# A change to a kernel

A Trainium2 kernel in raw Bass. Each change is traced through the code before it is run; then its result is given, and at the end why.

## The inputs

From the reference program:

~~~python
kernel_name = 'mk_gnn_preln_d2_gnn_r32_069f83'
~~~

The reference program's inputs, by name, type and shape:

~~~text
x: float32 [3125, 256]
src: int32 [50000]
dst: int32 [50000]
edge_type_16: int32 [50000]
edge_weight1: float32 [50000, 1]
L0_gnn_W_pool: float32 [256, 256]
L0_gnn_b_pool: float32 [256]
L0_gnn_W_self: float32 [256, 256]
L0_gnn_b_self: float32 [256]
L0_gnn_W_neigh: float32 [256, 256]
L0_gnn_b_neigh: float32 [256]
L1_gnn_task_embedding: float32 [256]
L1_gnn_edge_emb: float32 [16, 256]
L1_gnn_msg_W: float32 [256, 256]
L1_gnn_msg_b: float32 [256]
L1_gnn_att_W1: float32 [1024, 256]
L1_gnn_att_b1: float32 [256]
L1_gnn_att_W2: float32 [256, 1]
L1_gnn_att_b2: float32 [1]
L1_gnn_edge_scale: float32 []
L1_gnn_ma_W1: float32 [256, 512]
L1_gnn_ma_b1: float32 [512]
L1_gnn_ma_W2: float32 [512, 512]
L1_gnn_ma_b2: float32 [512]
L1_gnn_up_W1: float32 [512, 256]
L1_gnn_up_b1: float32 [256]
L1_gnn_up_W2: float32 [256, 256]
L1_gnn_up_b2: float32 [256]
L1_gnn_ua_W1: float32 [256, 512]
L1_gnn_ua_b1: float32 [512]
L1_gnn_ua_W2: float32 [512, 512]
L1_gnn_ua_b2: float32 [512]
L1_gnn_ln_g: float32 [256]
L1_gnn_ln_b: float32 [256]
~~~

## The kernel

This version passes the check below. Parts that the changes do not touch are left out, as marked.

~~~python
import concourse.bass as bass
from concourse import mybir
from contextlib import ExitStack
from itertools import count
def gnn_two_layers(nc, A, out):
    fp32, bf16, i32 = mybir.dt.float32, mybir.dt.bfloat16, mybir.dt.int32
    ALU, ACT, AX = mybir.AluOpType, mybir.ActivationFunctionType, mybir.AxisListType
    P = 128
    N, D = A["x"].shape
    E = A["src"].shape[0]
    TY = A["L1_gnn_edge_emb"].shape[0]
    WIN = P - TY
    NT = -(-N // WIN)
    LAST = N - (NT - 1) * WIN
    GN = 4
    NG = NT // GN
    assert NG * GN == NT and D == 2 * P
# ... lines 18 to 36 stand in the diff
    CH = -(-E // P)
    CL = E - (P - 1) * CH
# ... lines 39 to 42 left out
    GJ = 4
    NGJ = -(-CH // GJ)
# ... lines 45 to 53 stand in the diff
    hp_d = nc.dram_tensor("hp_d", [NT * WIN, D], fp32, kind="Internal").ap()
    pm_d = nc.dram_tensor("pm_d", [NT * WIN, 2 * D], fp32, kind="Internal").ap()
    hb_d = nc.dram_tensor("hb_d", [NT * WIN, D], fp32, kind="Internal").ap()
    def bc(ap2, m):
        p, n = ap2.shape
        return ap2.rearrange("p (a n) -> p a n", a=1).to_broadcast([p, m, n])
    def bi(ap2, m):
        p, n = ap2.shape
        return ap2.rearrange("p (n a) -> p n a", a=1).to_broadcast([p, n, m])
# ... lines 63 to 65 left out
    with top:
        def sbt(name, shape, dt, ctx=top):
            return ctx.enter_context(nc.sbuf_tensor(name, shape, dt))
        ps = top.enter_context(nc.psum_tensor("ps", [P, 8 * 512], fp32))
        x = sbt("x_sb", [WIN, NT * D], fp32)
        acc = sbt("acc", [P, NT * AW], fp32)
        ident = sbt("ident", [P, P], fp32)
        iof = sbt("iof", [P, P], fp32)
        pcol = sbt("pcol", [P, 1], fp32)
        srcs = sbt("srcs", [P, NGR * SG], i32)
        edgef = sbt("edgef", [P, NGR * 2 * SG], fp32)
        wins = sbt("wins", [1, SLOTS], i32)
# ... lines 78 to 85 left out
        halves = sbt("halves", [P, 2 * GW], bf16)
# ... lines 87 to 94 left out
        c2 = sbt("c2", [P, 2], fp32)
        upw2 = sbt("upw2", [P, 2 * D], fp32)
# ... lines 97 to 103 stand in the diff
        chain_w = sbt("chain_w", [P, CH], fp32, chains)
        chain_next = sbt("chain_next", [P, 1], i32, chains)
        chain_prev = sbt("chain_prev", [P, 1], i32, chains)
# ... lines 107 to 112 left out
        with b1:
            def s(name, shape, dt):
                return sbt(name, shape, dt, b1)
# ... lines 116 to 122 left out
            io_i = s("io_i", [P, P], i32)
            pc_i = s("pc_i", [P, 1], i32)
# ... lines 125 to 137 left out
            pads_set = sem("pads_set")
# ... lines 139 to 162 left out
            def load_x(eng, i):
# ... lines 164 to 166 left out
                else:
# ... lines 168 to 172 left out
                    eng.dma_start(x3[whole:LAST, NT - 1, :], A["x"][(NT - 1) * WIN + whole:N, :]).then_inc(x_in[i], 16)
# ... lines 174 to 178 left out
            def _(eng):
                for i in range(0, NG, 2):
                    load_x(eng, i)
                eng.wait_ge(pads_set, 1)
                most = (P - 1) * CH
                w1 = A["edge_weight1"].rearrange("e o -> (e o)")
                for t, a in ((chain_src, A["src"]), (chain_w, w1), (chain_dst, A["dst"])):
# ... lines 186 to 188 left out
                    eng.dma_start(t[P - 1:P, 0:CL], a[most:E].rearrange("(p e) -> p e", p=1)).then_inc(chain_in, 16)
# ... lines 190 to 239 left out
            def _(eng):
                eng.memset(ident[:, :], 0.0).then_inc(id_set, 1)
                eng.wait_ge(id_set, 1)
                eng.affine_select(out=ident[:, :], in_=ident[:, :], compare_op=ALU.not_equal, fill=1.0,
                                  base=0, pattern=[[-1, P]], channel_multiplier=1).then_inc(id_set, 1)
                eng.iota(io_i[:, :], [[1, P]], base=0, channel_multiplier=0).then_inc(io_set, 1)
                eng.iota(pc_i[:, :], [[0, 1]], base=0, channel_multiplier=1).then_inc(io_set, 1)
# ... lines 247 to 282 left out
            def _(eng):
# ... lines 284 to 288 left out
                eng.memset(chain_prev[:, :], -1).then_inc(pads_set, 1)
# ... lines 290 to 295 left out
                eng.tensor_scalar(wrap[:, :], pcol[:, :], float(WIN), float(-WIN), ALU.is_ge, ALU.mult).then_inc(io_read, 1)
# ... lines 297 to 309 left out
                def scales(i):
# ... lines 311 to 314 left out
                    eng.scalar_tensor_tensor(out=nb[:, g], in0=mv3[:, g, 0], scalar=-1.0, in1=rs[:, g],
                                             op0=ALU.mult, op1=ALU.mult).then_inc(nb_ready, 1)
                stats(0)
                stats(1)
                for i in range(NG + 2):
# ... lines 320 to 323 left out
                    if i >= 2:
# ... lines 325 to 329 left out
                        for n, (k0, k1) in enumerate(halves_of(o)):
                            eng.wait_ge(mm_ready, o + n + 1)
                            eng.tensor_tensor(hpb[o % 2][:, k0 * D:k1 * D].rearrange("p (k d) -> p k d", k=k1 - k0),
                                              bank(4 + 2 * (o % 2), 2)[0:WIN, k0 * D:k1 * D].rearrange("p (k d) -> p k d", k=k1 - k0),
                                              bc(bpool[:, :], k1 - k0), ALU.add).then_inc(evac, 1)
# ... lines 335 to 352 left out
        SMALL = [after_nt + D + 2 * NT]
        for cols_of in (D, D, NT * 6, NT * 2, NT, NT, NT, SG):
            SMALL.append(SMALL[-1] + cols_of)
        assert SMALL[-1] <= NT * AW and SMALL[0] <= 13 * ROW
        w0 = acc[0:NGR, SMALL[-2]:SMALL[-1]]
# ... lines 358 to 360 left out
        def node_rows(eng, i, to):
            for k in range(GN):
                t = i * GN + k
                eng.indirect_dma_start(to[:, k * D:(k + 1) * D], None, hist_d[:, :] if i else hist_d[0:P * CH + 1, :],
                                       bass.IndirectOffsetOnAxis(ap=end_i[:, t:t + 1], axis=0)).then_inc(ngot[i % 4], 16)
        b2 = ExitStack()
        with b2:
            def s(name, shape, dt):
                return sbt(name, shape, dt, b2)
# ... lines 370 to 372 left out
            def sem2(name):
                second_sems.append(nc.alloc_semaphore(name))
                return second_sems[-1]
# ... lines 376 to 381 left out
            part_i = s("part_i", [P, CH], i32)
# ... lines 383 to 400 left out
            run_i = s("run_i", [P, 1], i32)
            first_end = s("first_end", [P, 1], i32)
            tied = up[:, 2560:2560 + GN * WIN]
            link = s("link", [P, P], fp32)
            run = s("run", [P, 2 * (P + 1)], fp32)
# ... lines 406 to 424 stand in the diff
            cum = s("cum", [NGR, NT], fp32)
            wf = s("wf", [NGR, SG], fp32)
# ... lines 427 to 435 stand in the diff
            maw1, maw2, uaw1, uaw2 = (acc[:, a * D:b * D] for a, b in ((0, 4), (4, 12), (12, 16), (16, 24)))
# ... lines 437 to 456 left out
            turned = sem2("turned")
# ... lines 458 to 460 left out
            io_set2 = sem2("io_set2")
# ... lines 462 to 466 left out
            mm_ready = sem2("mm_ready2")
# ... lines 468 to 482 stand in the diff
            flds_ready = sem2("flds_ready")
# ... lines 484 to 504 left out
            EVEN = NGR // 16 * 16
# ... lines 506 to 535 left out
            def cols_in(eng, t, name, sem):
                with nc.allow_non_contiguous_dma(reason="vectors of a few hundred elements as columns"):
# ... lines 538 to 542 left out
            def _(eng):
# ... lines 544 to 548 left out
                eng.wait_ge(pads_set, 1)
                main = ER // 16 * 16
                for f, name in ((1, "dst"), (0, "src"), (2, "edge_type_16")):
                    to = nat_ii[:, f * ROW:(f + 1) * ROW]
                    eng.dma_start(to[0:main, :], A[name][0:main * ROW].rearrange("(p e) -> p e", e=ROW)).then_inc(edges_in, 16)
                    for r in range(main, ER):
                        n = min(ROW, E - r * ROW)
                        eng.dma_start(to[r:r + 1, 0:n], A[name][r * ROW:r * ROW + n].rearrange("(p e) -> p e", p=1)).then_inc(edges_in, 16)
# ... lines 557 to 563 left out
                for q in range(NHJ):
# ... lines 565 to 568 left out
                    if q == 2:
                        eng.wait_ge(link_out, 32)
                        eng.dma_start(link[:, :], prow(link_d, P)).then_inc(link_in, 16)
# ... lines 572 to 589 stand in the diff
                        eng.dma_start(w2b[:, :], prow(A["L1_gnn_att_W2"].rearrange("d o -> (d o)"), P)).then_inc(late_in, 16)
                        eng.dma_start(b2c[:, :], prow(A["L1_gnn_att_b2"], P)).then_inc(late_in, 16)
# ... lines 592 to 595 left out
                        rows_of(eng, msgw, "L1_gnn_msg_W", params_in)
                        eng.dma_start(ab1, prow(A["L1_gnn_att_b1"], TY)).then_inc(rows_in, 16)
# ... lines 598 to 604 stand in the diff
            @block.gpsimd
            def _(eng):
                numbers = sorted(old.num for old in first_sems)
                assert numbers == list(range(numbers[0], numbers[-1] + 1))
                eng.sem_clear(range(numbers[0], numbers[-1] + 1))
                for q in range(NGJ):
                    if q >= RINGG:
                        eng.wait_ge(gw_ready, (q - RINGG + 1) * GJ)
                    for j in range(q * GJ, min(CH, (q + 1) * GJ)):
                        eng.indirect_dma_start(row_at(j), None, hp_d[:, :],
# ... lines 615 to 621 stand in the diff
                eng.wait_ge(link_out, 32)
                eng.wait_ge(ends_out, 1)
# ... lines 624 to 626 left out
                eng.indirect_dma_start(mend, None, hist_d[0:P * CH + 1, :],
                                       bass.IndirectOffsetOnAxis(ap=first_end[:, 0:1], axis=0)).then_inc(mend_in, 16)
# ... lines 629 to 669 left out
            def _(eng):
# ... lines 671 to 699 left out
                def window_starts():
                    eng.wait_ge(cnt_ready, NT)
                    eng.matmul(bank(0)[0:NGR, P:P + NT + 1], ones[0:ER, 0:NGR], cnt[:, :], start=True, stop=True).then_inc(starts_ready, 1)
# ... lines 703 to 764 left out
                for j in range(CH):
# ... lines 766 to 773 left out
                    if j == J_TURN:
                        eng.wait_ge(want_ready, 1)
# ... lines 776 to 796 left out
                for _ in range(14):
                    eng.matmul(bank(2)[:, 0:P], ident[:, :], ident[:, :], start=True, stop=True)
                eng.wait_ge(stepped, CH)
                for hf in range(2):
                    ins = eng.transpose(bank(4)[:, hf * P:(hf + 1) * P], state_at(CH - 1)[:, hf * P:(hf + 1) * P], ident[:, :])
                ins.then_inc(turned, 1)
                eng.wait_ge(ran, 2)
                for hf in range(2):
                    ins = eng.transpose(bank(5)[:, hf * P:(hf + 1) * P], run[:, hf * (P + 1):hf * (P + 1) + P], ident[:, :])
# ... lines 806 to 808 left out
            def _(eng):
                step = count(1)
                def after(ins):
                    ins.then_inc(prep, 1)
                    eng.wait_ge(prep, next(step))
# ... lines 814 to 823 left out
                after(eng.tensor_scalar(smask[:, 1:CH], off[:, 0:CH - 1], -NEG, None, ALU.mult))
                eng.tensor_tensor(edge[:, 2:3], own[:, 0:1], edge[:, 0:1], ALU.is_equal)
                eng.tensor_tensor(edge[:, 3:4], own[:, 0:1], own[:, CH - 1:CH], ALU.is_equal)
                after(eng.tensor_scalar(edge[:, 4:5], edge[:, 10:11], -1.0, 1.0, ALU.mult, ALU.add))
                eng.tensor_tensor(edge[:, 5:6], edge[:, 2:3], edge[:, 3:4], ALU.mult)
                after(eng.tensor_tensor(edge[:, 7:8], edge[:, 3:4], edge[:, 4:5], ALU.mult))
                eng.tensor_scalar(edge[:, 6:7], edge[:, 5:6], -1.0, NEG, ALU.add, ALU.mult).then_inc(link_set, 1)
                after(eng.tensor_scalar(edge[:, 7:8], edge[:, 7:8], -1.0, 1.0, ALU.mult, ALU.add))
                after(eng.tensor_tensor(edge[:, 8:9], edge[:, 7:8], edge[:, 2:3], ALU.mult))
# ... lines 833 to 839 left out
                    eng.scalar_tensor_tensor(out=state_at(j), in0=state_at(j - 1) if j else first_state[:, :],
                                             scalar=smask[:, j:j + 1], in1=weighted_at(j), op0=ALU.add, op1=ALU.max).then_inc(stepped, 1)
# ... lines 842 to 855 stand in the diff
                        after(eng.tensor_copy(part_i[:, :], quo[:, :]))
                    if part == 1:
                        after(eng.tensor_copy(quo[:, :], part_i[:, :]))
                        after(eng.scalar_tensor_tensor(out=low[:, :], in0=quo[:, :], scalar=float(-WIN), in1=own[:, :],
                                                       op0=ALU.mult, op1=ALU.add))
                    if part == 2:
                        after(eng.tensor_scalar(off[:, :], low[:, :], 0.0, None, ALU.is_lt))
                        after(eng.tensor_tensor(quo[:, :], quo[:, :], off[:, :], ALU.subtract))
                    if part == 3:
                        after(eng.tensor_scalar(off[:, :], low[:, :], float(WIN), None, ALU.is_ge))
                        after(eng.tensor_tensor(quo[:, :], quo[:, :], off[:, :], ALU.add))
                    if part == 4:
                        after(eng.scalar_tensor_tensor(out=low[:, :], in0=quo[:, :], scalar=float(-WIN), in1=own[:, :],
                                                       op0=ALU.mult, op1=ALU.add))
                        eng.tensor_copy(edge[:, 9:10], quo[:, 0:1])
                        eng.wait_ge(wT_ready, 1)
                        after(eng.tensor_copy(iop, iof[:, :]))
# ... lines 873 to 884 stand in the diff
                    eng.tensor_scalar(junk[0:ER, :], nat_f, float(w * WIN), 0.0,
# ... lines 886 to 902 stand in the diff
                        after(eng.tensor_tensor_scan(cum[:, :], nsl[:, :], zero[:, :], 0.0, ALU.add, ALU.add))
                    if part == 2:
                        for k in range(SG):
                            eng.tensor_scalar(junk[0:NGR, k * NT:(k + 1) * NT], cum[:, :], jf[:, k:k + 1], 0.0, ALU.is_le, ALU.add,
                                              accum_out=wf[:, k:k + 1])
                            ins = eng.scalar_tensor_tensor(out=junk[0:NGR, 128 + k * NT:128 + (k + 1) * NT], in0=cum[:, :],
                                                           scalar=jf[:, k:k + 1], in1=nsl[:, :], op0=ALU.is_le, op1=ALU.mult,
                                                           accum_out=cp[:, k:k + 1])
                        after(ins)
# ... lines 912 to 927 stand in the diff
                        eng.wait_ge(starts_ready, 1)
                    if q >= RINGB:
                        eng.wait_ge(hot_used, q - RINGB + 1)
                    jj = slice(q * BJ, q * BJ + n)
                    eng.tensor_tensor(node_hot[r][:, 0:n * WIN].rearrange("p (k c) -> p k c", k=n), bc(iop[:, 0:WIN], n),
                                      bi(low[:, jj], WIN), ALU.is_equal)
                    eng.tensor_tensor(win_hot[r][:, 0:n * NT].rearrange("p (k c) -> p k c", k=n), bc(iop[:, 0:NT], n),
                                      bi(quo[:, jj], NT), ALU.is_equal).then_inc(hot_made, 1)
                def weights(part):
# ... lines 937 to 943 left out
                    if part == 1:
                        eng.wait_ge(gain_ready, 2)
                        after(eng.tensor_scalar(gain[:, :], gain[:, :], 0.5, 1.0, ALU.mult, ALU.add))
                        eng.tensor_tensor(v3[:, :], gain[:, 0:2], gain[:, 2:4], ALU.mult)
                        ins = eng.tensor_tensor(c1[:, :], msgb, gain[:, 0:2], ALU.mult)
                        after(ins)
                        after(eng.tensor_tensor(c1[:, :], c1[:, :], v2[:, 2:4], ALU.add))
                        after(eng.tensor_tensor(c1[:, :], c1[:, :], gain[:, 2:4], ALU.mult))
                        for k in range(2):
                            ins = eng.tensor_copy(c1B[:, k * TY:(k + 1) * TY], c1[:, k:k + 1].to_broadcast([P, TY]))
                        for k in range(2):
                            ins = eng.tensor_scalar(vw[:, k * D:(k + 1) * D], upw1[:, (2 + k) * D:(3 + k) * D], v3[:, k:k + 1], None, ALU.mult)
                        ins.then_inc(tv, 1)
                    if part == 2:
# ... lines 958 to 962 left out
                        after(eng.tensor_tensor(rres, rsb, rpart[:, 0:D], ALU.subtract))
                    if part == 3:
                        after(eng.tensor_copy(rpart[:, D:2 * D], rres))
                        after(eng.tensor_tensor(rres2, rres, rpart[:, D:2 * D], ALU.subtract))
# ... lines 967 to 973 left out
                        eng.tensor_copy(em[:, :], bank(5)[0:TY, 0:D]).then_inc(em_taken, 1)
# ... lines 975 to 981 stand in the diff
                    eng.tensor_scalar(tied_n[:, :], tied_w[:, :], edge[:, 11:12], None, ALU.mult)
                    after(eng.scalar_tensor_tensor(out=edge[:, 13:14], in0=edge[:, 11:12], scalar=float(CH), in1=edge[:, 12:13],
                                                   op0=ALU.mult, op1=ALU.add))
                    eng.tensor_scalar(first_end[:, :], edge[:, 13:14], float(-(CH + 1)), None, ALU.add)
                def ends(part):
# ... lines 987 to 989 left out
                    if part == 1:
# ... lines 991 to 993 left out
                        eng.tensor_scalar(keep, end_0[:, 0:GN], -1.0, NEG, ALU.add, ALU.mult)
                        after(eng.tensor_copy(end_t[:, :], bank(0)[0:WIN, NT:2 * NT]))
                        after(eng.tensor_tensor_scan(end_f[:, :], end_t[:, :], zeros_n[:, :], 0.0, ALU.add, ALU.add))
                        after(eng.tensor_tensor(end_f[:, :], end_f[:, :], end_t[:, :], ALU.subtract))
                        after(eng.tensor_tensor(end_f[:, :], bank(0)[0:WIN, 0:NT], end_f[:, :], ALU.add))
                    if part == 2:
                        eng.tensor_scalar(end_z[:, :], cnt_n[:, :], 0.0, None, ALU.is_equal)
                        after(eng.tensor_scalar(end_t[:, :], end_f[:, :], -1.0, float(P * CH + 1), ALU.mult, ALU.add))
                        after(eng.tensor_tensor(end_t[:, :], end_t[:, :], end_z[:, :], ALU.mult))
# ... lines 1003 to 1005 left out
                        after(eng.scalar_tensor_tensor(out=end_t[:, late], in0=bank(0)[0:WIN, 2 * NT + GN:3 * NT], scalar=float(P * CH),
                                                       in1=end_f[:, late], op0=ALU.add, op1=ALU.subtract))
                        after(eng.tensor_tensor(end_t[:, late], end_t[:, late], end_0[:, late], ALU.mult))
# ... lines 1009 to 1050 left out
                eng.wait_ge(turned, 1)
# ... lines 1052 to 1064 left out
        with b34:
            def s(name, shape, dt):
                return sbt(name, shape, dt, b34)
# ... lines 1068 to 1120 left out
            fld_step = sem("fld_step")
# ... lines 1122 to 1126 left out
            z_ready = sem("z_ready")
# ... lines 1128 to 1138 left out
            acc3 = acc[:, 0:NT * AW].rearrange("p (w c) -> p w c", c=AW)
            block = b34.enter_context(nc.Block())
            U0, US = 6, 7
            assert U0 + US * (NT // 2 - 1) + 1 < NGR
# ... lines 1143 to 1146 left out
            def slots_in(g):
                return min(SG, USED - g * SG)
            def gath3(r):
                return gath[r].rearrange("p (k c) -> p k c", k=SG)
            def node_rows_of(i):
# ... lines 1152 to 1164 stand in the diff
                return bank(2, 2) if i < QE else bank(2 * (i % 2), 2)
            def rows_by_k(t):
# ... lines 1167 to 1174 left out
            def _(eng):
# ... lines 1176 to 1181 left out
                for i in range(NG):
# ... lines 1183 to 1185 left out
                    for k0, k1 in pm_parts(i):
                        eng.wait_ge(pm_a, 2 * i + (k1 + 1) // 2)
                        eng.wait_ge(pm_v, 2 * i + k1 // 2)
                        rows = slice((i * GN + k0) * WIN, (i * GN + k1) * WIN)
# ... lines 1190 to 1202 stand in the diff
                        for d, t in ((node_row_d, row_n), (type_row_d, row_t)):
                            for g0, g1 in ((0, EVEN), (EVEN, NGR)):
                                eng.dma_start(d.rearrange("(g e) -> g e", g=NGR)[g0:g1, :], t[g0:g1, :]).then_inc(rows_out, 16)
                eng.wait_ge(rows_out, 64)
                eng.wait_ge(n_ready, NG)
                eng.dma_start(acc3[WIN:P, :, 0:D], bc(em[:, :], NT)).then_inc(em_in, 16)
                for n, g in enumerate(range(0, NGR, KG)):
                    if n >= 2:
                        eng.wait_ge(hot_ready, g - KG)
                    cols_n = (min(g + KG, NGR) - g) * GW
                    key_r = key[n % 2][:, 0:cols_n]
                    eng.dma_start(key_r[0:WIN, :], prow(node_row_d[g * GW:g * GW + cols_n], WIN)).then_inc(key_in[n % 2], 16)
                    eng.dma_start(key_r[WIN:P, :], prow(type_row_d[g * GW:g * GW + cols_n], TY)).then_inc(key_in[n % 2], 16)
# ... lines 1216 to 1220 left out
            def _(eng):
                def root(i):
                    g = slice(i * GN, (i + 1) * GN)
                    eng.wait_ge(var_ready, i + 1)
# ... lines 1225 to 1230 stand in the diff
                    if i + 2 < NG:
                        if i >= 2:
# ... lines 1233 to 1244 stand in the diff
                eng.memset(acc[0:WIN, :], 0.0).then_inc(acc_zero, 1)
                eng.wait_ge(n_turned, NG)
                eng.wait_ge(t_ready, NG)
                put_all(eng)
                eng.wait_ge(cols_taken, FLD)
                for g in range(NGR):
# ... lines 1251 to 1254 left out
                    for k in range(slots_in(g)):
                        eng.indirect_dma_start(gath3(g % RING)[:, k, 0:2 * D], None, pm_d[:, :],
                                               bass.IndirectOffsetOnAxis(ap=srcs[:, g * SG + k:g * SG + k + 1], axis=0))\
                           .then_inc(got[g % RING], 16)
            @block.tensor
            def _(eng):
# ... lines 1261 to 1265 left out
                def turn_n(i):
# ... lines 1267 to 1273 left out
                    for k in range(GN):
                        for hf in range(2):
                            ins = eng.transpose(bank(2, 2)[:, k * 256 + hf * WIN:k * 256 + (hf + 1) * WIN],
                                                node_rows_of(i)[:, k * D + hf * P:k * D + hf * P + P], ident[0:WIN, 0:WIN])
                    ins.then_inc(n_turned, 1)
                def neigh(i):
# ... lines 1280 to 1282 left out
                    for k in range(GN):
                        for hf in range(2):
                            at = (i * GN + k) * ACW0 + hf * WIN
                            ins = eng.matmul(bank(0, 2)[0:WIN, k * D:(k + 1) * D], acc[:, at:at + WIN],
                                             wn[:, hf * D:(hf + 1) * D], start=hf == 0, stop=hf == 1)
                    ins.then_inc(n_ready, 1)
                def turn_h(i):
# ... lines 1290 to 1293 left out
                    for k in range(GN):
                        for hf in range(2):
                            ins = eng.transpose(bank(4, 2)[:, k * 256 + hf * WIN:k * 256 + (hf + 1) * WIN],
                                                h[i % 2][:, k * D + hf * P:k * D + hf * P + P], ident[0:WIN, 0:WIN])
# ... lines 1298 to 1321 left out
                def turn_fields():
                    eng.wait_ge(n_put, NG)
                    eng.wait_ge(x1_ready, NG)
                    eng.wait_ge(flds_ready, 1)
# ... lines 1326 to 1332 stand in the diff
                        eng.matmul(bank(b)[:, 0:P], ident[:, :], ident[:, :], start=True, stop=True)
                choose()
# ... lines 1335 to 1349 left out
                eng.wait_ge(cols_taken, FLD)
# ... lines 1351 to 1355 left out
                def edge_step(g, r, n):
                    if has(g):
# ... lines 1358 to 1362 left out
                        eng.wait_ge(got[r], n * (16 * SG) + 16 * slots_in(g))
                        for k in range(slots_in(g)):
                            to = bank(2 * (g % 2), 2)[:, k * D:(k + 1) * D]
                            for part in range(3):
# ... lines 1367 to 1374 stand in the diff
                    if p is not None:
# ... lines 1376 to 1382 left out
                    if has(g - 2):
                        q = (g - 2) % RING
                        eng.wait_ge(place_ready, g - 1)
                        for k in range(slots_in(g - 2)):
# ... lines 1387 to 1396 left out
            def _(eng):
                def put_n(i):
                    eng.wait_ge(n_turned, i + 1)
                    eng.activation(acc[:, i * GN * ACW0:(i + 1) * GN * ACW0].rearrange("p (k c) -> p k c", k=GN),
# ... lines 1401 to 1435 left out
                eng.wait_ge(cols_ready, FLD)
# ... lines 1437 to 1443 left out
                def edge_step(g, r, n):
                    if has(g):
                        for half in range(2):
                            eng.wait_ge(z_ready, g * 2 + half + 1)
# ... lines 1448 to 1458 left out
                    if has(g - 1):
# ... lines 1460 to 1466 left out
                        for k in range(slots_in(g - 1)):
# ... lines 1468 to 1472 left out
            def _(eng):
# ... lines 1474 to 1500 left out
                def shifts(i):
                    g = slice(i * GN, (i + 1) * GN)
                    eng.wait_ge(rs_ready, i + 1)
                    eng.scalar_tensor_tensor(out=nb[:, g], in0=mv3[:, g, 0], scalar=-1.0, in1=rs[:, g],
                                             op0=ALU.mult, op1=ALU.mult).then_inc(nb_ready, 1)
# ... lines 1506 to 1510 left out
                def biases(i):
# ... lines 1512 to 1516 left out
                    eng.tensor_tensor(rows_by_k(hb[i % 2]), rows_by_k(h[i % 2]), bc(upb2, GN), ALU.add).then_inc(hb_ready, 1)
# ... lines 1518 to 1536 stand in the diff
                        src = bank(b)[:, 0:SG * NGR].rearrange("p (k g) -> p g k", k=SG)
                        to = srcs[:, :].rearrange("p (g k) -> p g k", k=SG) if f == 0 else edgef4[:, :, {2: 0, 1: 1}[f], :]
                        eng.tensor_copy(to, src).then_inc(cols_taken, 1)
                def q_residue(i):
                    wait(eng, q_low, i)
                    eng.wait_ge(q_hi, i + 1)
                    eng.tensor_tensor(qr3, rows_by_k(q_bank(i)[0:WIN, :]), qw3[0:WIN, i * GN:(i + 1) * GN, 0:D], ALU.subtract).then_inc(q_res, 1)
                def q_lowest(i):
                    eng.wait_ge(q_mid, i + 1)
                    win = slice(i * GN, (i + 1) * GN)
                    eng.tensor_tensor(qw3[0:WIN, win, 2 * D:3 * D], qr3, qw3[0:WIN, win, D:2 * D], ALU.subtract).then_inc(q_low, 1)
# ... lines 1548 to 1577 left out
                def match_keys(g):
                    n, at = g // KG, g % KG * GW
                    eng.wait_ge(key_in[n % 2], (n // 2 + 1) * 32)
                    eng.tensor_tensor(hot[g % 2], key[n % 2][:, at:at + GW], pnum.to_broadcast([P, GW]), ALU.is_equal).then_inc(hot_ready, 1)
                eng.wait_ge(pm_v, 2 * NG)
                eng.wait_ge(pm_a, 2 * NG)
                eng.tensor_copy(ramp, iof[:, :]).then_inc(ramp_set, 1)
# ... lines 1585 to 1587 left out
                def edge_step(g, r, n):
# ... lines 1589 to 1595 left out
                    if has(g):
                        e0 = g * (2 * SG)
                        eng.tensor_tensor(gath3(r)[:, :, 2 * D:SW], bc(ramp[:, 0:TY], SG), bi(edgef[:, e0:e0 + SG], TY), ALU.is_equal)
                        eng.tensor_tensor(place[r % 3][:, :].rearrange("p (k t) -> p k t", k=SG), bc(ramp[:, 0:WIN], SG),
                                          bi(edgef[:, e0 + SG:e0 + 2 * SG], WIN), ALU.is_equal).then_inc(match_ready, 1)
# ... lines 1601 to 1611 left out
        with b5:
            def s(name, shape, dt):
                return sbt(name, shape, dt, b5)
# ... lines 1615 to 1657 left out
            def _(eng):
# ... lines 1659 to 1673 left out
                eng.dma_start(out[full + whole:N, :], x3[whole:LAST, NT - 1, :]).then_inc(stored, 16)
# ... lines 1675 to 1763 left out
            def _(eng):
# ... lines 1765 to 1771 left out
                eng.tensor_tensor(a4, a4, bi(rd[:, :], TY), ALU.mult).then_inc(scaled, 1)
# ... lines 1773 to 1799 left out
                def shifts(i):
                    g = slice(i * GN, (i + 1) * GN)
                    eng.wait_ge(rs_ready, i + 1)
                    eng.scalar_tensor_tensor(out=nb[:, g], in0=mv3[:, g, 0], scalar=-1.0, in1=rs[:, g],
                                             op0=ALU.mult, op1=ALU.mult).then_inc(nb_ready, 1)
                def put(i):
                    for n, (k0, k1) in enumerate(parts[i]):
# ... lines 1807 to 1809 left out
                        eng.tensor_tensor(y3, y3, bc(lng[:, :], k1 - k0), ALU.mult).then_inc(gained, 1)
# ... lines 1811 to 1843 left out
~~~

## The check

Each version is built for the chip and then run in the instruction-level simulator with its race detector on. The run must end, and the outputs must be finite and agree with the reference within bounds. A version can fail by a data race, a semaphore race, a deadlock, NaN or inf, wrong values, a read of memory that it has not written, or a refusal by the build. The simulator fills memory that was never written with NaN and refuses most reads of bytes that still belong to an earlier tile.

## Change 1, to the kernel above

~~~diff
--- before.py
+++ after.py
@@ -18,19 +18,15 @@
     ROW = 512
     ER = -(-E // ROW)
     EL = E - (ER - 1) * ROW
-    BLK = 32
     FLD = 3
     SW = 2 * D + TY
     AW = D + TY
-    NB = ER * ROW // BLK
     SG = 4
-    RB = P // BLK
-    SLOTS = (E + NT * (BLK - 1 + P - 1)) // P
+    SLOTS = (E + NT * (P - 1)) // P
     USED = SLOTS
     NGR = -(-SLOTS // SG)
     SLOTS = NGR * SG
-    assert NGR <= P
-    RC = -(-SLOTS * RB // P)
+    assert NGR <= P and E + P <= ER * ROW
     NPAD = 4000.0
     NEG = 3.0e38
     GW = SG * P
@@ -45,9 +41,9 @@
     assert 0 < CL <= CH
     hist_d = nc.dram_tensor("hist_d", [P * CH + 1 + P, D], fp32, kind="Internal").ap()
     link_d = nc.dram_tensor("link_d", [P], fp32, kind="Internal").ap()
-    blocks_d = nc.dram_tensor("blocks_d", [NB + 1, FLD * BLK], fp32, kind="Internal").ap()
-    want_d = nc.dram_tensor("want_d", [RC * P], i32, kind="Internal").ap()
-    rec_d = nc.dram_tensor("rec_d", [RC * P, FLD * BLK], fp32, kind="Internal").ap()
+    fields_t = nc.dram_tensor("fields_d", [ER * ROW, FLD], fp32, kind="Internal")
+    fields_d = fields_t.ap()
+    slots_d = fields_d.rearrange("e (f a) -> (e f) a", a=1)
     win_d = nc.dram_tensor("win_d", [SLOTS], i32, kind="Internal").ap()
     node_row_d = nc.dram_tensor("node_row_d", [SLOTS * P], bf16, kind="Internal").ap()
     type_row_d = nc.dram_tensor("type_row_d", [SLOTS * P], bf16, kind="Internal").ap()
@@ -97,7 +93,7 @@
         w2b = sbt("w2b", [P, D], fp32)
         b2c = sbt("b2c", [P, 1], fp32)
         esc = sbt("esc", [P, 1], fp32)
-        want = sbt("want", [P, RC], i32)
+        want = sbt("want", [P, SG], i32)
         chains = ExitStack()
         chain_src = sbt("chain_src", [P, CH], i32, chains)
         chain_dst = sbt("chain_dst", [P, CH], i32, chains)
@@ -406,19 +402,12 @@
             hT = s2("hT_s", [P, GN * 2 * WIN], fp32)
             nat_ii = acc[0:ER, 0:3 * ROW].bitcast(i32)
             nat_f = acc[0:ER, 5 * ROW:6 * ROW]
-            blk = acc[0:ER, 8 * ROW:(8 + FLD) * ROW]
+            fld = acc[0:ER, 8 * ROW:(8 + FLD) * ROW]
             junk = acc[:, 13 * ROW:14 * ROW]
-            blk4 = blk.rearrange("p (b f e) -> p b f e", f=FLD, e=BLK)
-            padb = s("padb", [1, FLD * BLK], fp32)
             cnt = s("cnt", [ER, NT + 1], fp32)
             j_i = s("j_i", [NGR, SG], i32)
-            r_i = s("r_i", [NGR, SG * RB], i32)
             jf = s("jf", [NGR, SG], fp32)
-            rf = s("rf", [NGR, SG * RB], fp32)
             s_f = s("s_f", [NGR, NT + 1], fp32)
-            s_i = s("s_i", [NGR, NT + 1], i32)
-            fb_i = s("fb_i", [NGR, NT + 1], i32)
-            fb = s("fb", [NGR, NT + 1], fp32)
             nsl = s("nsl", [NGR, NT], fp32)
             nsl_i = s("nsl_i", [NGR, NT], i32)
             zero = s("zero", [NGR, NT], fp32)
@@ -427,9 +416,6 @@
             w_i = s("w_i", [NGR, SG], i32)
             cp = s("cp", [NGR, SG], fp32)
             sb0 = s("sb0", [NGR, SG], fp32)
-            wantf = s("wantf", [NGR, SG * RB], fp32)
-            want_i = s("want_i", [NGR, SG * RB], i32)
-            want_pad = s("want_pad", [1, RC * P - SLOTS * RB], i32)
             v1 = s("v1", [P, 8], fp32)
             v3 = s("v3", [P, 2], fp32)
             c1 = s("c1", [P, 2], fp32)
@@ -468,15 +454,13 @@
             x_added = sem2("x_added")
             pads_set = sem2("pads_set2")
             edges_in = sem2("edges_in")
-            blk_ready = sem2("blk_ready")
-            blk_out = sem2("blk_out")
+            fld_ready = sem2("fld_ready")
+            fld_out = sem2("fld_out")
             cnt_ready = sem2("cnt_ready")
             starts_ready = sem2("starts_ready")
             want_ready = sem2("want_ready")
             want_out = sem2("want_out")
             want_in = sem2("want_in")
-            recs_in = sem2("recs_in")
-            recs_out = sem2("recs_out")
             nat_in = sem2("nat_in")
             rows_ready = sem2("rows_ready")
             rows_out = sem2("rows_out")
@@ -572,18 +556,13 @@
                         rows_of(eng, attw[:, 0:8 * D], "L1_gnn_att_W1", attw_in)
                         rows_of(eng, upw1[:, :], "L1_gnn_up_W1", attw_in)
                     if q == 3:
-                        eng.wait_ge(blk_ready, 2)
-                        eng.dma_start(blocks_d[0:NB, :].rearrange("(p b) f -> p (b f)", p=ER), blk).then_inc(blk_out, 16)
-                        eng.dma_start(blocks_d[NB:NB + 1, :], padb[:, :]).then_inc(blk_out, 16)
+                        eng.wait_ge(fld_ready, 1)
+                        eng.dma_start(fields_d.rearrange("(p e) f -> p (e f)", p=ER), fld).then_inc(fld_out, 16)
                     if q == 12:
                         eng.wait_ge(want_ready, 1)
-                        eng.dma_start(want_d[0:SLOTS * RB].rearrange("(p c) -> p c", p=NGR), want_i[:, :]).then_inc(want_out, 16)
-                        eng.dma_start(want_d[SLOTS * RB:RC * P].rearrange("(p c) -> p c", p=1), want_pad[:, :]).then_inc(want_out, 16)
                         eng.dma_start(win_d.rearrange("(p c) -> p c", p=NGR), w_i[:, :]).then_inc(want_out, 16)
                     if q == 13:
-                        eng.wait_ge(want_out, 48)
-                        with nc.allow_non_contiguous_dma(reason="a small table of indices turned over"):
-                            eng.dma_start(want[:, :], want_d.rearrange("(c p) -> p c", p=P)).then_inc(want_in, 16)
+                        eng.wait_ge(want_out, 16)
                         eng.dma_start(wins[:, :], win_d.rearrange("(a c) -> a c", a=1)).then_inc(want_in, 16)
                     if q == 15:
                         rows_of(eng, upw2[:, :], "L1_gnn_up_W2", late_in)
@@ -598,7 +577,7 @@
                     if q == 28:
                         eng.wait_ge(cnt_ready, NT)
                         eng.wait_ge(want_ready, 1)
-                        eng.wait_ge(blk_out, 32)
+                        eng.wait_ge(fld_out, 16)
                         for t, name in ((maw1, "L1_gnn_ma_W1"), (uaw1, "L1_gnn_ua_W1"), (maw2, "L1_gnn_ma_W2"), (uaw2, "L1_gnn_ua_W2")):
                             rows_of(eng, t, name, task_in)
                 eng.wait_ge(late_in, 64)
@@ -615,7 +594,6 @@
                                                bass.IndirectOffsetOnAxis(ap=chain_src[:, j:j + 1], axis=0)).then_inc(got[q % RINGG], 16)
                     if q == 0:
                         eng.iota(j_i[:, :], [[1, SG]], base=0, channel_multiplier=SG).then_inc(io_set2, 1)
-                        eng.iota(r_i[:, :], [[0, SG], [1, RB]], base=0, channel_multiplier=0).then_inc(io_set2, 1)
                         eng.iota(run_i[:, :], [[0, 1]], base=1, channel_multiplier=1).then_inc(io_set2, 1)
                 for r in range(RINGH):
                     eng.wait_ge(saved[r], 16 * sum(len(stores(q)) for q in range(r, NHJ, RINGH)))
@@ -842,14 +820,12 @@
                 def set_pads():
                     n3 = nat_ii[:, :].rearrange("p (f e) -> p f e", f=FLD)
                     eng.memset(n3[:, 1, :], int(NPAD))
-                    eng.memset(n3[:, 0:3:2, :], 0).then_inc(pads_set, 1)
+                    eng.memset(n3[:, 2, :], 0)
+                    eng.tensor_scalar(n3[:, 0, :].rearrange("p (a e) -> p a e", e=P), bc(iof[0:ER, :], ROW // P), float(N // P), None,
+                                      ALU.mult).then_inc(pads_set, 1)
                     eng.memset(cnt[:, :], 0.0)
                     eng.memset(zero[:, :], 0.0)
                     eng.memset(zeros_n[:, :], 0.0)
-                    eng.tensor_scalar(padb[:, 0:BLK], iof[0:1, 0:BLK], 97.0, None, ALU.mult)
-                    eng.memset(padb[:, BLK:2 * BLK], NPAD)
-                    eng.memset(padb[:, 2 * BLK:3 * BLK], 0.0).then_inc(blk_ready, 1)
-                    eng.memset(want_pad[:, :], NB)
                 def split_nodes(part):
                     if part == 0:
                         after(eng.tensor_scalar(quo[:, :], own[:, :], 1.0 / WIN, 0.5 / WIN - 0.5, ALU.mult, ALU.add))
@@ -873,12 +849,8 @@
                 def fields():
                     eng.wait_ge(edges_in, 16 * 9)
                     ni = nat_ii[:, :].rearrange("p (f e) -> p f e", f=FLD)
-                    def be(ap):
-                        return ap.rearrange("p (b e) -> p b e", e=BLK)
                     after(eng.tensor_copy(nat_f, ni[:, 1, :]))
-                    eng.tensor_copy(blk4[:, :, 0, :], be(ni[:, 0, :]))
-                    eng.tensor_copy(blk4[:, :, 1, :], be(nat_f))
-                    eng.tensor_copy(blk4[:, :, 2, :], be(ni[:, 2, :])).then_inc(blk_ready, 1)
+                    eng.tensor_copy(fld.rearrange("p (e f) -> p f e", f=FLD), ni).then_inc(fld_ready, 1)
                 def count_window(w):
                     if w > 1:
                         eng.wait_ge(cnt_ready, w - 1)
@@ -886,17 +858,12 @@
                                       ALU.is_lt, ALU.add, accum_out=cnt[:, w:w + 1]).then_inc(cnt_ready, 1)
                 def slots(part):
                     if part == 0:
-                        eng.wait_ge(io_set2, 3)
+                        eng.wait_ge(io_set2, 2)
                         eng.tensor_copy(jf[:, :], j_i[:, :])
-                        after(eng.tensor_copy(rf[:, :], r_i[:, :]))
                         eng.wait_ge(starts_ready, 1)
                         after(eng.tensor_copy(s_f[:, :], bank(0)[0:NGR, P:P + NT + 1]))
-                        after(eng.tensor_copy(s_i[:, :], s_f[:, :]))
-                        after(eng.tensor_scalar(fb_i[:, :], s_i[:, :], BLK.bit_length() - 1, None, ALU.arith_shift_right))
-                        after(eng.tensor_copy(fb[:, :], fb_i[:, :]))
                     if part == 1:
-                        after(eng.scalar_tensor_tensor(out=nsl[:, :], in0=fb[:, 0:NT], scalar=float(-BLK), in1=s_f[:, 1:NT + 1],
-                                                       op0=ALU.mult, op1=ALU.add))
+                        after(eng.tensor_tensor(nsl[:, :], s_f[:, 1:NT + 1], s_f[:, 0:NT], ALU.subtract))
                         after(eng.tensor_scalar(nsl_i[:, :], nsl[:, :], float(P - 1), None, ALU.add))
                         after(eng.tensor_scalar(nsl_i[:, :], nsl_i[:, :], P.bit_length() - 1, None, ALU.arith_shift_right))
                         after(eng.tensor_copy(nsl[:, :], nsl_i[:, :]))
@@ -912,16 +879,14 @@
                     if part == 3:
                         for k in range(SG):
                             ins = eng.scalar_tensor_tensor(out=junk[0:NGR, 256 + k * (NT + 1):256 + (k + 1) * (NT + 1)], in0=iof[0:NGR, 0:NT + 1],
-                                                           scalar=wf[:, k:k + 1], in1=fb[:, :], op0=ALU.is_equal, op1=ALU.mult,
+                                                           scalar=wf[:, k:k + 1], in1=s_f[:, :], op0=ALU.is_equal, op1=ALU.mult,
                                                            accum_out=sb0[:, k:k + 1])
                         eng.tensor_scalar(w0, wf[:, :], float(WIN), None, ALU.mult).then_inc(w0_ready, 1)
                         eng.tensor_scalar(w_i[:, :], wf[:, :], float(NT - 1), None, ALU.min)
                         after(eng.tensor_tensor(cp[:, :], jf[:, :], cp[:, :], ALU.subtract))
-                        after(eng.scalar_tensor_tensor(out=sb0[:, :], in0=cp[:, :], scalar=float(RB), in1=sb0[:, :],
+                        after(eng.scalar_tensor_tensor(out=sb0[:, :], in0=cp[:, :], scalar=float(P), in1=sb0[:, :],
                                                        op0=ALU.mult, op1=ALU.add))
-                        after(eng.tensor_tensor(wantf[:, :].rearrange("p (k r) -> p k r", k=SG), bi(sb0[:, :], RB),
-                                                rf[:, :].rearrange("p (k r) -> p k r", k=SG), ALU.add))
-                        eng.tensor_scalar(want_i[:, :], wantf[:, :], float(NB), None, ALU.min).then_inc(want_ready, 1)
+                        eng.tensor_scalar(want[0:NGR, :], sb0[:, :], float(E), float(FLD), ALU.min, ALU.mult).then_inc(want_ready, 1)
                 def batch(q):
                     n, r = in_batch(q), q % RINGB
                     if q == 0:
@@ -975,7 +940,7 @@
                 def tie():
                     first = slice(0, 1)
                     eng.tensor_scalar(tied_b[:, :], iof[:, 0:WIN], low[:, first], None, ALU.is_equal)
-                    eng.wait_ge(io_set2, 3)
+                    eng.wait_ge(io_set2, 2)
                     eng.tensor_copy(edge[:, 11:12], run_i[:, :])
                     eng.tensor_scalar(off[:, :], own[:, :], own[:, first], 0.0, ALU.is_equal, ALU.add, accum_out=edge[:, 12:13])
                     after(eng.tensor_scalar(tied_w[:, :], iof[:, 0:NT], edge[:, 9:10], edge[:, 8:9], ALU.is_equal, ALU.mult))
@@ -1152,13 +1117,9 @@
                 return first_rows(i) if i < 2 else ngb[i % 2]
             QE = 3
             qf = qw[:, QE * GN * (3 * D):].bitcast(fp32)
-            per = SG * RB * FLD * BLK
-            o_nat, o_fld, o_row = RC * FLD * BLK, RC * FLD * BLK + per, RC * FLD * BLK + per + FLD * GW
-            recs = qf[:, 0:o_nat]
-            nat = qf[0:NGR, o_nat:o_fld]
-            nat4 = nat.rearrange("p (b f e) -> p b f e", f=FLD, e=BLK)
-            flds = qf[0:NGR, o_fld:o_row]
-            flds3 = flds.rearrange("p (f e) -> p f e", f=FLD)
+            o_row = GW * FLD
+            nat = qf[0:NGR, 0:o_row]
+            nat3 = nat.rearrange("p (e f) -> p e f", f=FLD)
             row_n, row_t = (qf[0:NGR, c:c + GW // 2].bitcast(bf16) for c in (o_row, o_row + GW // 2))
             REC_AT, FLD_AT, COL_AT = 2, 4, NG - 1
             def q_bank(i):
@@ -1190,13 +1151,7 @@
                         eng.dma_start(pm_d[rows, :].rearrange("(k p) d -> p k d", p=WIN), rows_by_k(pm[i % 2])[:, k0:k1, :])\
                            .then_inc(pm_out[i % 2], 16)
                     if i == REC_AT:
-                        eng.wait_ge(recs_in, 16 * RC)
-                        eng.dma_start(rec_d.rearrange("(c p) f -> p c f", p=P),
-                                      recs.rearrange("p (c f) -> p c f", c=RC)).then_inc(recs_out, 16)
-                        eng.wait_ge(recs_out, 16)
-                        groups = rec_d[0:SLOTS * RB, :].rearrange("(g b) f -> g (b f)", g=NGR)
-                        for g0, g1 in ((0, EVEN), (EVEN, NGR)):
-                            eng.dma_start(nat[g0:g1, :], groups[g0:g1, :]).then_inc(nat_in, 16)
+                        eng.wait_ge(nat_in, 16 * SG)
                         eng.dma_start(qw3[WIN:P, :, :], bc(rpart, NT)).then_inc(types_in, 16)
                     if i == FLD_AT:
                         eng.wait_ge(rows_ready, 2)
@@ -1225,6 +1180,11 @@
                     eng.tensor_tensor(rs[:, g], ve[:, g], power[:, 0:GN], ALU.pow).then_inc(rs_ready, 1)
                 eng.memset(power[:, :], -0.5).then_inc(power_set, 1)
                 eng.wait_ge(power_set, 1)
+                eng.wait_ge(fld_out, 16)
+                eng.wait_ge(want_ready, 1)
+                for k in range(SG):
+                    eng.indirect_dma_start(nat[:, k * P * FLD:(k + 1) * P * FLD], None, slots_d,
+                                           bass.IndirectOffsetOnAxis(ap=want[0:NGR, k:k + 1], axis=0)).then_inc(nat_in, 16)
                 eng.wait_ge(mend_out, 16)
                 node_rows(eng, 1, first_rows(1))
                 for i in range(NG):
@@ -1233,12 +1193,6 @@
                             eng.wait_ge(n_turned, i + 1)
                         node_rows(eng, i + 2, ngb[i % 2])
                     root(i)
-                    if i == 0:
-                        eng.wait_ge(want_in, 32)
-                        eng.wait_ge(blk_out, 32)
-                    for c in range(i * RC // (REC_AT + 1), (i + 1) * RC // (REC_AT + 1)) if i <= REC_AT else ():
-                        eng.indirect_dma_start(recs[:, c * FLD * BLK:(c + 1) * FLD * BLK], None, blocks_d[:, :],
-                                               bass.IndirectOffsetOnAxis(ap=want[:, c:c + 1], axis=0)).then_inc(recs_in, 16)
                 eng.wait_ge(n_ready, NG)
                 eng.wait_ge(hb_ready, NG)
                 eng.wait_ge(x_biased, NG)
@@ -1326,7 +1280,7 @@
                     for f, b in enumerate((2, 3, 0)):
                         for k in range(SG):
                             ins = eng.transpose(bank(b)[:, k * NGR:(k + 1) * NGR],
-                                                flds[:, f * GW + k * P:f * GW + (k + 1) * P], ident[0:NGR, 0:NGR])
+                                                nat3[:, k * P:(k + 1) * P, f], ident[0:NGR, 0:NGR])
                         ins.then_inc(cols_ready, 1)
                 def keep_warm(n, b=6):
                     for _ in range(n):
@@ -1367,8 +1321,8 @@
                                 eng.matmul(to, hot[g % 2][:, k * P:(k + 1) * P],
                                            qw[:, bass.ds(w[k] * (3 * D) + part * D, D)], start=part == 0, stop=False)
                             ins = eng.matmul(to, ident[:, :], gath3(r)[:, k, 0:D], start=False, stop=True)
-                            if slots_in(g) < SG:
-                                ins.then_inc(z_ready, 2)
+                            if k == slots_in(g) - 1:
+                                ins.then_inc(z_ready, 2 - k // 2)
                             elif k % 2 == 1:
                                 ins.then_inc(z_ready, 1)
                     p = pair_of(g)
@@ -1518,19 +1472,14 @@
                     xg = x3[:, i * GN:(i + 1) * GN, :]
                     eng.tensor_tensor(xg, xg, bc(lnb, GN), ALU.add).then_inc(x_biased, 1)
                 def slot_fields():
-                    e1 = flds3[:, 1, :]
+                    e1 = nat3[:, :, 1]
                     e1k = e1.rearrange("p (k e) -> p k e", k=SG)
-                    eng.wait_ge(nat_in, 32)
+                    eng.wait_ge(nat_in, 16 * SG)
                     eng.wait_ge(w0_ready, 1)
-                    eng.tensor_copy(e1.rearrange("p (b e) -> p b e", e=BLK), nat4[:, :, 1, :]).then_inc(fld_step, 1)
-                    for f in (0, 2):
-                        ins = eng.tensor_copy(flds3[:, f, :].rearrange("p (b e) -> p b e", e=BLK), nat4[:, :, f, :])
-                    ins.then_inc(fld_step, 1)
+                    eng.tensor_tensor(e1k, e1k, bi(w0, P), ALU.subtract).then_inc(fld_step, 1)
                     eng.wait_ge(fld_step, 1)
-                    eng.tensor_tensor(e1k, e1k, bi(w0, P), ALU.subtract).then_inc(fld_step, 1)
-                    eng.wait_ge(fld_step, 3)
                     eng.tensor_copy(row_n, e1).then_inc(flds_ready, 1)
-                    eng.tensor_copy(row_t, flds3[:, 2, :]).then_inc(rows_ready, 2)
+                    eng.tensor_copy(row_t, nat3[:, :, 2]).then_inc(rows_ready, 2)
                 def take_fields():
                     for f, b in enumerate((2, 3, 0)):
                         eng.wait_ge(cols_ready, f + 1)
~~~

### Trace

1. Hunks in order.
- Constants: `BLK`, `NB`, `RB`, `RC` go; `SLOTS = (E + NT * (P - 1)) // P`; new assert `E + P <= ER * ROW`.
- DRAM: `blocks_d`, `want_d`, `rec_d` replaced by `fields_d` [ER*ROW, 3] and its view `slots_d` [ER*ROW*3, 1].
- `want` becomes [P, SG].
- Second block buffers: `blk` renamed `fld`, same bytes of `acc`; `padb`, `r_i`, `rf`, `s_i`, `fb_i`, `fb`, `wantf`, `want_i`, `want_pad` go.
- Semaphores: `blk_ready`/`blk_out` become `fld_ready`/`fld_out`; `recs_in`, `recs_out` go.
- DMA queue: one store of `fld`; only `win_d` on `want_out`; only `wins` on `want_in`; q == 28 waits `fld_out` 16.
- GpSimd: `r_i` iota goes.
- `set_pads`: field 0 padded from `iof`.
- `fields`: one interleaving copy.
- `slots`, `tie`: `io_set2` 2; `nsl` from `s_f` differences; `want` written directly.
- Third block: `nat` at `qf` offset 0, `flds` goes, `nat3` new.
- `REC_AT`: waits `nat_in` 64.
- GpSimd: four gathers into `nat`; the `recs` gathers go, with the waits `want_in` 32 and `blk_out` 32.
- `turn_fields` transposes `nat3`.
- `z_ready` increments rewritten.
- `slot_fields` works in place on `nat3`.

2. Semaphore counts. `fld_ready`: one increment in `fields`, wait 1. `fld_out`: one DMA, 16, waited as 16 at q == 28 and before the gathers. `want_out`: one DMA, 16, wait 16. `io_set2`: `j_i` and `run_i`, 2, both waits say 2. `nat_in`: four gathers, 64, both waits say `16 * SG` = 64, the full sum. `fld_step`: one increment, wait 1. All six match.

3. `want_in`. Before, two DMAs gave 32; now only `wins` gives 16. Does a wait for 32 survive? The GpSimd wait `want_in, 32` is removed. Who then orders the `wins` load against its reader? The lines that read `wins` (presumably the source of `w[k]` in the TensorE `edge_step`) are left out, as is any other wait on `want_in`. The diff alters no other such wait. The load belongs to the second block and the consumer to the third. Whether the end of a block covers an unwaited DMA is not shown. A chain through the removed wait could have existed: GpSimd, `recs_in`, `nat_in`, `flds_ready`, TensorE. That chain is gone. This point stays open on unseen lines; no printed line shows a reader racing.

4. `set_pads`. The new `tensor_scalar` writes field 0 as int32 from fp32 `iof` times `float(N // P)`: values 0 to 127·(N//P), below N, so valid rows of `pm_d`. Shape [ER, 4, 128] on both sides, since ROW // P = 4. Neighbours on VectorE write fields 1 and 2, disjoint columns. `pads_set` rides on the last of the three, so the edge loads behind `wait_ge(pads_set, 1)` follow it. The Trainium skill page "PSUM — Partial Sum Buffer" states that the VectorE queue is strict FIFO. `iof` is written in the first block, and the removed `padb` line read it at this same point.

5. `fields`. After `edges_in` 144, `nat_f` is copied, then `fld` viewed `p (e f) -> p f e` receives `ni` [ER, 3, 512], int32 to fp32. `fld` is columns 4096 to 5632 of `acc`; `nat_ii` is 0 to 1536; `nat_f` 2560 to 3072. No overlap. Edge n = p·512 + e lands at `fields_d[n, f]`, flat 3n + f. All ER·512 rows are written, pads with destination 4000, so the gather source holds no unwritten byte.

6. Slot arithmetic. `s_f[w]` counts edges with destination below w·WIN, so `nsl[w] = ceil((s[w+1] − s[w]) / 128)`. The sum is at most (E + 127·NT) // 128 = `USED`. For slot j, `wf` counts windows with `cum <= j`, `cp` becomes j minus the slots before, and `sb0 = s[wf] + 128·cp`. Slot 0: window 0, start 0. Slot 1 of that window: start 128. The last slot of a window runs into the next window's edges; their offset `dst − w0` is at least WIN, matching neither `ramp[:, 0:WIN]` nor a node partition. Those overrun edges existed in the block layout too, and `row_n` matches only on partitions below WIN. Past the used slots `wf` = NT, `s_f[NT]` = E, and `min` clamps to E: pad edges only, offset 4000 − NT·WIN, far from 0..WIN. `want` = 3·start, exact in fp32.

7. Same-engine order in `slots`. `s_f` is written under `after`; `nsl` under `after`. The accumulated `sb0` is followed by three instructions, the last under `after`, then read. The final `want` write follows an `after` and raises `want_ready`. `w_i` is written earlier and covered by those waits. Closed.

8. The gathers. Each index reads 384 elements from flat offset `want`; the largest is 3E + 384 ≤ 3·ER·512 by the new assert. `edges_in` 144 = 9 DMAs = 3 × (1 + ER − main) gives ER − main = 2; E is 50000, so ER·ROW = 98·512 = 50176, E + P = 50128, NGR = 105, and the assert holds. Each index fetches 384 rows of a [·, 1] view, while the other gathers fetch one row per index. The Trainium skill does not say how the builder sizes such a gather; the view `slots_d` is shaped for a length taken from the destination. No cast occurs, both sides fp32. Inputs are ordered by `fld_out` 16 and `want_ready` 1; only partitions 0 to NGR of `want` are read, all written.

9. Destination bytes. `nat` is `qf[0:NGR, 0:1536]`, where `recs` began. The `recs` gathers at i == 0 waited only on `want_in` and `blk_out`, at the start of the same block, so no wait for a prior user in this block is dropped among printed lines. `row_n`, `row_t` occupy 1536 to 2048, the same width as before at a lower offset. The broadcast into `qw3[WIN:P]` waits `nat_in` 64, so it follows the gathers. Its overlap with `nat` needs NGR > WIN; the old `nat`, `flds` had a partition extent at least as large and were read after it, so that overlap is excluded by the passing layout's correctness.

10. `slot_fields`. The subtract rewrites field 1 in place with stride 3, then `fld_step` 1, then `row_n` raises `flds_ready` 1, `row_t` raises `rows_ready` 2. `turn_fields` waits `flds_ready` 1: field 1 is final, fields 0 and 2 are covered by `nat_in`. The `row_t` copy and the transposes only read. The transpose input is fp32 with element step 3 along the partition, a legal later-dim step. Later writes of `qw` windows from QE onward stood behind the same readers when `flds` lay in that span.

11. `z_ready`. Four slots: k = 1 gives 1, k = 3 gives 2 − 1 = 1, total 2. One slot: 2 at k = 0. Two slots: 2 at k = 1. Three slots: 1 at k = 1, 1 at k = 2. Every group totals 2, and waits `g*2 + half + 1` are met after the right matmuls. With one or two slots the value jumps by 2 in one increment; the old branch added 2 at every slot of a short group, which is right for one slot only. The reader's handling of unused slots is left out.

12. Weighing. Counts agree, indices stay in bounds, and every printed new read has its wait. Open risks: the 384-element gather on a width-1 view and the unseen ordering of `wins`. The riskiest new access is the gather into `nat`, closed by `wait_ge(fld_out, 16)`, `wait_ge(want_ready, 1)` and the clamp to E. The forecast is a pass.

Verdict before the run: it passes the check (chance of passing: 62 in 100).

### Result

The version failed with a semaphore race.

~~~text
SemaphoreRace: The program ends on core 0 but no engine of the core is ordered after these semaphore increments. Wait for each on core 0 before the program ends (a plain Pool drain also waits for Pool's own DMAs):
  semaphore $175 want_in: SP (I-595) (incremented it to 16)
~~~

## Trying a fix

Step 3 saw it: GpSimd's `want_in` wait is gone. The message's $175 is `want_in`; SP, I-595, is the `wins` load that raises it to 16. No engine is ever ordered after that increment. A wait for 16 before the gathers also restores the chain through `nat_in` and `flds_ready` to TensorE.

~~~diff
--- before.py
+++ after.py
@@ -1181,4 +1181,5 @@
                 eng.memset(power[:, :], -0.5).then_inc(power_set, 1)
                 eng.wait_ge(power_set, 1)
+                eng.wait_ge(want_in, 16)
                 eng.wait_ge(fld_out, 16)
                 eng.wait_ge(want_ready, 1)
~~~

Only the `wins` load raises `want_in`, so 16 is its full count. SP issues that load in the second block, and nothing it waits for there depends on the third block, so the wait cannot close a cycle. The gathers then carry the order on through `nat_in`. The remaining risk is a fault behind this one: the message names one semaphore, and wrong values from the 384-element gathers may only be compared after it. Chance of passing: 88 in 100.

The patched version passed the check.

The run confirms that the wait cures the reported race, that it closes no cycle, and that the values agree with the reference; the patched version was not run on a chip. The gathers do not read `wins`. That TensorE's reader needs the chain is not shown: the failed run got to the program's end with no race reported at a reader of `wins`. No run tested the other hunks alone.

## Why change 1 failed

The message gives the rule for a DMA's increment such as this one: some engine must be ordered after it before the program ends. Earlier, one GpSimd wait for 32 covered both DMAs on `want_in`.

Harm on a chip is unsettled. The Trainium skill page "DMA: Bandwidth & Descriptors" names the completion semaphore as an author's ordering. It also says an increment lands only after earlier writes of the same DMA engine, so later waited DMAs may have covered this load.

The trace in hindsight. Step 3 found the place ("The GpSimd wait `want_in, 32` is removed", "That chain is gone") and then let it go: "This point stays open on unseen lines; no printed line shows a reader racing." It allowed that an unprinted wait or a block end might cover the load.

The printed counts make a hidden wait unlikely. A surviving wait for 32 would now hang. A wait for 16 would have been met ambiguously by two DMAs in the passing kernel, unless it was already ordered after one of them. The diff adds no new wait on `want_in`. The third block's waits on `fld_out`, `want_ready` and `w0_ready` were a further sign that the kernel does not rely on block ends for everything.

The step also looked only for a racing reader, not for an increment left without any wait. Step 2 left `want_in` out of its six matched semaphores. Step 12 listed "the unseen ordering of `wins`" yet ranked the gather as riskiest.

Step 9 says that the `recs` gathers "waited only on `want_in` and `blk_out`". They also stood behind `wait_ge(mend_out, 16)` and the `var_ready` wait in `root(0)`, and the new gathers come before both. The patched version keeps that position and passes, so this was not the fault.

To carry over. When a change deletes a wait on a semaphore and an increment that it covered stays, check that some engine is still ordered after that increment. If the diff lowers the total, deletes the wait and adds none, the remaining increment is likely waited on by no one; a wait left at the old total would hang.
